# A change to a kernel

A Trainium2 kernel in raw Bass. Each change is traced through the code before it is run; then its result is given, and at the end why.

## The inputs

From the reference program:

~~~python
kernel_name = 'mk_adaln_attn_ffn_d1_seqx_r4_6756a5'
~~~

The reference program's inputs, by name, type and shape:

~~~text
x: float32 [64, 64, 512]
itok_B_0_7: int32 [64]
fside_8xS_0: float32 [8, 64]
itok_B_1_198: int32 [64]
L0_cond_weights: float32 [8, 64, 64]
L0_attn_Wq: float32 [512, 512]
L0_attn_Wk: float32 [512, 512]
L0_attn_Wv: float32 [512, 512]
L0_attn_Wo: float32 [512, 512]
L0_cond2_weights: float32 [200, 64, 64]
L0_ffn_w_up: float32 [1024, 512]
L0_ffn_w_down: float32 [512, 1024]
~~~

## The kernel

This version passes the check below. Parts that the changes do not touch are left out, as marked.

~~~python
from contextlib import ExitStack
import concourse.bass as bass
from concourse import mybir
ALU = mybir.AluOpType
ACT = mybir.ActivationFunctionType
AX = mybir.AxisListType
F32 = mybir.dt.float32
F32R = mybir.dt.float32r
BF16 = mybir.dt.bfloat16
I32 = mybir.dt.int32
RADD = bass.bass_isa.ReduceOp.add
P = 128
B, T, D = 64, 64, 512
H, DH = 16, 32
FF = 1024
NPAIR = B // 2
KC = D // P
FC = FF // P
HC = P // DH
GT = 2 * P
AHEAD = 4
MAGIC = 12582912.0
QB = 127.0
EPS = 1e-5
N_CST = H * T + P + P + HC
HALF = 2048
def adaln_attn_ffn(nc, x, idx1, bias_table, idx2, w1, wqT, wkT, wvT, woT, w2, upT, downT, cst, out):
    ctx = ExitStack()
    with ctx:
        def sb(name, shape, dt=F32):
            return ctx.enter_context(nc.sbuf_tensor(name, shape, dt))
        def sem(name):
            return ctx.enter_context(nc.semaphore(name))
        names = ["wk", "wq", "wv", "wo"]
        w_hi = {n: sb(f"{n}_hi", [P, KC, D], F32R) for n in names}
        w_lo = {n: sb(f"{n}_lo", [P, KC, D], F32R) for n in names}
        up_w = sb("up_w", [P, KC, FF], BF16)
        down_w = sb("down_w", [P, FC, D], BF16)
        cst_sb = sb("cst_sb", [P, N_CST])
# ... lines 40 to 86 left out
        ps01, ps23, ps45, ps67 = [ctx.enter_context(nc.psum_tensor(f"bank{i}{i + 1}", [P, 1024], F32)) for i in (0, 2, 4, 6)]
        bank = [ps[:, n * 512:n * 512 + 512] for ps in (ps01, ps23, ps45, ps67) for n in range(2)]
# ... lines 89 to 127 left out
        s_scale = sem("s_scale")
        s_down = sem("s_down")
        a_hhi = sem("a_hhi")
        a_qk = sem("a_qk")
        a_v = sem("a_v")
        a_exp = sem("a_exp")
        a_pt = sem("a_pt")
# ... lines 135 to 148 left out
        d_olo = sem("d_olo")
        d_x1 = sem("d_x1")
        d_colmax1 = sem("d_colmax1")
        d_max1 = sem("d_max1")
# ... lines 153 to 161 left out
        d_fly = sem("d_fly")
        d_colmax = sem("d_colmax")
        d_max2 = sem("d_max2")
        d_lim2 = sem("d_lim2")
        d_inv2 = sem("d_inv2")
        d_scale2 = sem("d_scale2")
        d_back2 = sem("d_back2")
        d_scaled = sem("d_scaled")
        d_round2 = sem("d_round2")
        d_q2t = sem("d_q2t")
        d_g = sem("d_g")
        d_out = sem("d_out")
        d_hlo1 = sem("d_hlo1")
        p_hlo = sem("p_hlo")
        p_pn = sem("p_pn")
        p_g = sem("p_g")
        p_glo = sem("p_glo")
        DOWN, WO, QK0, QK1, VAL, QK2, QK3 = range(7)
        N_STEP = NPAIR + 3
        N_JOBS = 2 * KC
        LAST_JOB = 4 * (NPAIR - 2)
        def pair(p):
            return 0 <= p < NPAIR
        def jobs_done(c, n):
            return N_JOBS + min(4 * c + n + 1, LAST_JOB)
        def next_group(c):
            return 4 * c < LAST_JOB
        def ring(c, n):
            return bank[2 + (7 * c + n) % 2]
        def cond_out(ps):
            return ps[:, :].rearrange("p (e n) -> p e n", e=2)[:, :, 0:KC * T].rearrange("p e (m t) -> p e m t", m=KC)
        def h_out(c):
            return cond_out((ps67, ps45)[c % 2] if c < AHEAD else ps01)
        pv_out = ps67[:, :].rearrange("p (b n) -> p b n", b=2)[:, :, 0:2 * P].rearrange("p b (a t) -> p b a t", a=KC // 2)
        def by_bank(t):
            return t.rearrange("p (a b) t -> p b a t", b=2)
        def by_batch(t):
            return t.rearrange("p m (e t) -> p e m t", e=2)
        def ffn_stage(n, half):
            return (late[:, :], hid[:].rearrange("p a b c -> p (a b c)"))[half]
        def ffn_half(n, half):
            return (up_w, down_w)[n][:].rearrange("p a b -> p (a b)")[:, half * HALF:(half + 1) * HALF]
        def butterflies(eng, src, dst, st, done):
            w = 1 << st
            sv = src.rearrange("p (a two w) t -> p a two w t", two=2, w=w)
            dv = dst.rearrange("p (a two w) t -> p a two w t", two=2, w=w)
            for n, op in enumerate((ALU.add, ALU.subtract)):
                eng.tensor_tensor(dv[:, :, n], sv[:, :, 0], sv[:, :, 1], op).then_inc(done, 1)
        def flat(t):
            return t[:].rearrange(("p a b -> p (a b)", "p a b c -> p (a b c)", "p a b c d -> p (a b c d)")[len(t.shape) - 3])
        STAGES = {"wk": [(k_bd, 0, KC)], "wq": [(s, 0, KC)], "wv": [(v_kd, 0, KC)], "wo": [(x1, 0, 2), (gT, 2, 3), (gT2, 3, 4)]}
        def part(w, k0, k1):
            return w[:, k0:k1, :].rearrange("p a b -> p (a b)")
        JOBS = [("wk", m) for m in range(KC)] + [("wq", m) for m in range(KC)]
        block = ctx.enter_context(nc.Block())
        def load_x(eng, p, sl):
            eng.dma_start(x_in[:, sl, :], x[bass.ds(p * P, P), :]).then_inc(s_cin1[sl], 16)
        def first_index(eng, p):
            return [eng.value_load(idx_sb[0:1, bass.ds(p * 2 + e, 1)], min_val=0, max_val=w1.shape[0] - 1) for e in range(2)]
# ... lines 221 to 231 left out
        def _(sp):
            sp.dma_start(idx_sb[0:1, 0:B], idx1.rearrange("(a n) -> a n", a=1)).then_inc(s_idx1, 16)
            sp.dma_start(idx_sb[0:1, B:2 * B], idx2.rearrange("(a n) -> a n", a=1)).then_inc(s_idx2, 16)
            def load_cond1(c, free):
                index = first_index(sp, c)
                sp.wait_ge(d_h, free)
                load_x(sp, c, c % 2)
                load_w1_bias(sp, c % 2, index)
            def load_cond2(c):
                sl = c % 2
                sp.dma_start(x_res[:, sl, :], x[bass.ds(c * P, P), :]).then_inc(s_cin2[sl], 16)
                for e in range(2):
                    b = sp.value_load(idx_sb[0:1, bass.ds(c * 2 + (e + B), 1)], min_val=0, max_val=w2.shape[0] - 1)
                    r = slice(e * T, e * T + T)
                    sp.dma_start(w2_in[r, sl, :], w2[bass.ds(b, 1)].rearrange("a c d -> (a c) d")).then_inc(s_cin2[sl], 16)
            load_x(sp, 0, 0)
            load_x(sp, 1, 1)
            sp.wait_ge(s_idx1, 16)
            load_w1_bias(sp, 0, first_index(sp, 0))
            sp.wait_ge(s_cin1[0], 80)
            sp.wait_ge(s_cin1[1], 80)
            sp.dma_start(cst_sb[:, H * T:], cst[:, H * T:]).then_inc(s_cst, 16)
            sp.dma_start(flat(pT), cst[:, 0:H * T]).then_inc(s_alibi, 16)
            for c in range(2, 6):
                load_cond1(c, c - 1)
            sp.wait_ge(s_idx2, 16)
            for c in range(2):
                load_cond2(c)
            for half in range(2):
                sp.wait_ge(s_fclip, half + 1)
                load_ffn_weight(sp, 1, half)
            for c in range(N_STEP):
                if pair(c + 6):
                    load_cond1(c + 6, c + 5)
                if pair(c - 3):
                    sp.wait_ge(d_out, c - 2)
                    sp.dma_start(out[bass.ds((c - 3) * P, P), :], out_sb[:, (c - 3) % 2, :]).then_inc(s_stored[(c - 3) % 2], 16)
                if c >= 1 and pair(c + 1):
                    sp.wait_ge(s_g, c)
                    load_cond2(c + 1)
            sp.wait_ge(s_stored[0], 16 * (NPAIR // 2))
            sp.wait_ge(s_stored[1], 16 * (NPAIR // 2))
        @block.tensor
        def _(pe):
# ... lines 276 to 283 left out
            def cond1(c):
                condition(h_out(c), x_in[:, c % 2, :], w1_in[:, c % 2, :]).then_inc(s_h, 1)
            def split_product(dst, lhs, rhs):
                parts = [(0, 0), (0, 1), (1, 0)]
                for k in range(KC):
                    for n, (a, b) in enumerate(parts):
                        mm = pe.matmul(dst, lhs(a, k), rhs(b, k), start=(k == 0 and n == 0),
                                       stop=(k == KC - 1 and n == 2))
                return mm
            def qk_job(group, job, dst):
                name, m = JOBS[job]
                w, h = (w_hi[name], w_lo[name]), (h_hi, h_lo)
                split_product(dst[:, 0:GT], lambda a, k: w[a][:, k, m * P:(m + 1) * P],
                              lambda b, k: h[b][:, group % 2, k, :]).then_inc(s_qk, 1)
            def keep_clock(n, bf, dst=bank[0]):
                for _ in range(n):
                    pe.matmul(dst, bf[:, 0:P], bf[:, 0:512], start=True, stop=True)
            def scores(c):
                pe.wait_ge(a_qk, N_JOBS + 8 * (c // 2))
                pe.wait_ge(a_kbd, c + 1)
                for m in range(KC):
                    for r in range(2):
                        rows = slice(r * T, r * T + T)
                        for e in range(2):
                            t0 = (c % 2) * P + e * T
                            dst = bank[r][e * T:e * T + T, :].rearrange("q (a h b k) -> q a b h k", a=2, h=2, b=2)
                            mm = pe.matmul(dst[:, m // 2, m % 2], qT[rows, (c // 2) % 2, m, t0:t0 + T],
                                           k_bd[rows, c % 2, m, :, e * T:e * T + T], start=True, stop=True)
                        if m == KC - 1:
                            mm.then_inc(s_s, 1)
            def qk(c, n):
                job = 4 * c + n
                if job % N_JOBS == 0:
                    pe.wait_ge(p_hlo, c + 4)
                if n == 0 and c >= 3:
                    pe.wait_ge(d_out, c - 2)
                elif n == 0 and c >= 1:
                    pe.wait_ge(a_qk, jobs_done(c - 1, 2))
                elif n == 0:
                    pe.wait_ge(a_v, 1)
                if n == 1 and c >= 1:
                    pe.wait_ge(d_x1, c)
                if n == 2:
                    pe.wait_ge(a_qk, jobs_done(c, 1))
                if n == 3:
                    pe.wait_ge(a_qk, jobs_done(c, 0))
                    pe.wait_ge(a_v, c + 1)
                qk_job(1 + job // N_JOBS, job % N_JOBS, ring(c, (QK0, QK1, QK2, QK3)[n]))
            def v_product(c):
                if c == 0:
                    pe.wait_ge(s_wlo, 3)
                elif next_group(c):
                    pe.wait_ge(a_qk, jobs_done(c, 0))
                else:
                    pe.wait_ge(d_out, c - 2)
                w, h = (w_hi["wv"], w_lo["wv"]), (h_hi, h_lo)
                t = slice((c % 2) * P, (c % 2) * P + P)
                split_product(ring(c, VAL), lambda a, k: h[a][:, (c // 2) % 2, k, t],
                              lambda b, k: w[b][:, k, :]).then_inc(s_v, 1)
            def w_total(n):
                pe.wait_ge(s_cst, 16)
                pe.wait_ge(s_fsum, 3 * n + 1)
                pe.matmul(ps_total, wsum[:, n, 5:6].broadcast_to([P, P]), had[:, 0:1], start=True, stop=True).then_inc(s_ftotal, 1)
            def turn_p(c, r):
                if r == 0 and pair(c + AHEAD):
                    pe.wait_ge(d_h, c + AHEAD + 1)
                pe.wait_ge(p_pn, 2 * c + r + 1)
                for m in range(KC):
                    j = 8 * r + 2 * m
                    mm = pe.transpose(bank[r][:, m * P:(m + 1) * P],
                                      s[:, c % 2, j:j + 2, :].rearrange("p h k -> p (h k)"), ident)
                mm.then_inc(s_pt, 1)
            def pv(c):
                if c >= 1:
                    pe.wait_ge(a_y, c)
                pe.wait_ge(a_pt, 2 * c + 2)
                for a in range(KC // 2):
                    for e in range(2):
                        n = a * P + e * T
                        for j in range(HC):
                            d = slice(j * DH, j * DH + DH)
                            for b in range(2):
                                rows = slice(b * T, b * T + T)
                                mm = pe.matmul(bank[6 + b][d, n:n + T], v_kd[rows, c % 4, e, a, d],
                                               pT[rows, j // 2, 2 * a + j % 2, e * T:e * T + T], start=True, stop=True)
                mm.then_inc(s_pv, 1)
            def o_product(c):
                if c == 0:
                    pe.wait_ge(s_wlo, 4)
                pe.wait_ge(d_olo, c + 1)
                if next_group(c):
                    pe.wait_ge(a_qk, jobs_done(c, 3))
                else:
                    pe.wait_ge(a_v, c + 1)
                w, o = (w_hi["wo"], w_lo["wo"]), (oT_hi, oT_lo)
                split_product(ring(c + 1, WO), lambda a, k: o[a][:, k, :],
                              lambda b, k: w[b][:, k, :]).then_inc(s_wo, 1)
            def cond2(c):
                pe.wait_ge(d_x1, c + 1)
                condition(cond_out(ps67), x1[:, c % 2, :], w2_in[:, c % 2, :]).then_inc(s_g, 1)
            def hadamard1(f):
                if f == 0:
                    pe.wait_ge(d_hadr, 1)
                pe.wait_ge(a_ghi, f + 1)
                pe.wait_ge(p_glo, f + 1)
                for part in (g_hi, g_lo):
                    mm = pe.matmul(bank[6], had_r[:, :], part[:].rearrange("p a b -> p (a b)"),
                                   start=part is g_hi, stop=part is g_lo)
                mm.then_inc(s_f1, 1)
            def turn_max1(f):
                pe.wait_ge(d_colmax1, f + 1)
                pe.transpose(ps_max1, y_max[:, :], ident).then_inc(s_maxt1, 1)
            def spread_scale1(f):
                pe.wait_ge(d_scale1, f + 1)
                pe.matmul(ps_scale1, sc1[:, f % 2, 3:4].broadcast_to([P, P]), ident, start=True, stop=True).then_inc(s_scale1, 1)
            def up(f, half):
                if half == 0:
                    pe.wait_ge(d_q1t, f + 1)
                if f == 0:
                    pe.wait_ge(s_fready, 2)
                for m in range(4 * half, 4 * half + 4):
                    for k in range(KC):
                        mm = pe.matmul(ps45[:, m * P:(m + 1) * P], up_w[:, k, m * P:(m + 1) * P], q1T[:, k, :],
                                       start=(k == 0), stop=(k == KC - 1))
                mm.then_inc(s_up, 1)
            def hadamard2(f, half):
                if f == 0:
                    pe.wait_ge(d_hadr, 1)
                pe.wait_ge(d_sqlo, 2 * f + half + 1)
                for part in (sq_hi, sq_lo):
                    mm = pe.matmul(bank[4 + half], had_r[:, :], part[:, 4 * half:4 * half + 4, :].rearrange("p a b -> p (a b)"),
                                   start=part is sq_hi, stop=part is sq_lo)
                mm.then_inc(s_f2, 1)
            def turn_max(f):
                pe.wait_ge(d_colmax, f + 1)
                pe.transpose(ps_max, hid_max[:, :], ident).then_inc(s_maxt, 1)
            def spread_scale(f):
                pe.wait_ge(d_scale2, f + 1)
                pe.matmul(ps_scale, sc2[:, f % 2, 4:5].broadcast_to([P, P]), ident, start=True, stop=True).then_inc(s_scale, 1)
            def down(f):
                if f == 0:
                    pe.wait_ge(s_fready, 4)
                pe.wait_ge(d_q2t, f + 1)
                if next_group(f + 2):
                    pe.wait_ge(a_qk, jobs_done(f + 2, 2))
                elif pair(f + 1):
                    pe.wait_ge(d_x1, f + 2)
                else:
                    pe.wait_ge(d_out, f - 1)
                for k in range(FC):
                    mm = pe.matmul(ring(f + 3, DOWN), q2T[:, k, :], down_w[:, k, :], start=(k == 0), stop=(k == FC - 1))
                mm.then_inc(s_down, 1)
            pe.wait_ge(s_zero, 1)
            keep_clock(27, zeros)
            def first_cond1(c):
                pe.wait_ge(s_cin1[c % 2], 80 * (c // 2 + 1))
                cond1(c)
            def next_cond1(c):
                pe.wait_ge(s_cin1[c % 2], (c // 2 + 3) * 80)
                pe.wait_ge(d_h, c + AHEAD)
                pe.wait_ge(d_alibi, 2 * c + 2)
                cond1(c + AHEAD)
            def first_job():
                for n, (w, h) in enumerate(((w_hi, h_hi), (w_lo, h_hi), (w_hi, h_lo))):
# ... lines 448 to 450 left out
                    for k in range(KC):
                        mm = pe.matmul(bank[2][:, 0:GT], w["wk"][:, k, 0:P], h[:, 0, k, :], start=(n == 0 and k == 0),
                                       stop=(n == 2 and k == KC - 1))
                mm.then_inc(s_qk, 1)
            first_cond1(0)
            first_cond1(1)
            keep_clock(7, zeros, bank[3])
            pe.wait_ge(s_wlo, 1)
            pe.wait_ge(a_hhi, 2)
            first_job()
            for job in range(1, 8):
                if job % KC == 0:
                    pe.wait_ge(s_wlo, job // KC + 1)
                if job >= 2:
                    pe.wait_ge(a_qk, job - 1)
                qk_job(0, job, bank[2 + job % 2])
                if job >= 6:
                    first_cond1(job - 4)
            for c in range(N_STEP):
                if pair(c):
                    scores(c)
                if c == 0:
                    w_total(0)
                    v_product(0)
                if pair(c - 2):
                    up(c - 2, 0)
                    up(c - 2, 1)
                if c == NPAIR + 2:
                    keep_clock(10, up_w[:, 0, :])
                if pair(c - 3):
                    down(c - 3)
                if c == NPAIR + 1:
                    keep_clock(6, up_w[:, 0, :])
                if c == 1:
                    qk(1, 0)
                if pair(c - 1):
                    o_product(c - 1)
                if pair(c - 2):
                    hadamard2(c - 2, 0)
                    hadamard2(c - 2, 1)
                if c == 1:
                    qk(1, 1)
                if pair(c - 1):
                    cond2(c - 1)
                if next_group(c) and c != 1:
                    qk(c, 0)
                    qk(c, 1)
                if pair(c + AHEAD):
                    next_cond1(c)
                if pair(c) and c > 0:
                    v_product(c)
                if c == 1:
                    w_total(1)
                if c == NPAIR:
                    keep_clock(12, up_w[:, 0, :])
                if c == NPAIR + 1:
                    keep_clock(22, up_w[:, 0, :])
                if pair(c - 2):
                    turn_max(c - 2)
                if pair(c - 1):
                    hadamard1(c - 1)
                if next_group(c):
                    qk(c, 2)
                if c == NPAIR:
                    keep_clock(6, up_w[:, 0, :])
                if pair(c - 1):
                    turn_max1(c - 1)
                if pair(c):
                    turn_p(c, 0)
                if c >= NPAIR:
                    keep_clock(5, up_w[:, 0, :])
                if pair(c - 2):
                    spread_scale(c - 2)
                if pair(c):
                    turn_p(c, 1)
                if next_group(c):
                    qk(c, 3)
                if pair(c - 1):
                    spread_scale1(c - 1)
                if pair(c):
                    pv(c)
        @block.scalar
        def _(act):
            def load_w(name, src):
                rows = src.rearrange("(k p) n -> p k n", p=P)
                for t, k0, k1 in STAGES[name]:
                    act.dma_start(flat(t).rearrange("p (k n) -> p k n", k=k1 - k0), rows[:, k0:k1, :]).then_inc(s_wraw[name], 16)
            def split_w(name):
                act.wait_ge(s_wraw[name], 16 * len(STAGES[name]))
                for t, k0, k1 in STAGES[name]:
                    ins = act.activation(part(w_hi[name], k0, k1), flat(t), ACT.Copy)
                ins.then_inc(a_whi, 1)
            def copy_hi(c):
                act.wait_ge(d_h, c + 1)
                act.activation(h_hi[:, (c // 2) % 2, :, (c % 2) * P:(c % 2) * P + P], h_sum[:, c % 2],
                               ACT.Copy).then_inc(a_hhi, 1)
            def copy_qk(count, group, job, src):
                act.wait_ge(s_qk, count)
                name, m = JOBS[job]
                act.activation((kT if name == "wk" else qT)[:, group % 2, m, :], src[:, 0:GT], ACT.Copy).then_inc(a_qk, 1)
            def copy_next_qk(c, n):
                job = 4 * c + n
                copy_qk(N_JOBS + job + 1, 1 + job // N_JOBS, job % N_JOBS, ring(c, (QK0, QK1, QK2, QK3)[n]))
            def copy_v(c):
                act.wait_ge(s_v, c + 1)
                blocks = ring(c, VAL).rearrange("t (a b n) -> t a b n", b=2, n=P)
                for e in range(2):
                    for b in range(2):
                        ins = act.activation(v_kd[b * T:b * T + T, c % 4, e], blocks[e * T:e * T + T, :, b, :], ACT.Copy)
                ins.then_inc(a_v, 1)
            def spread_k(c):
                act.wait_ge(a_qk, N_JOBS * (c // 2) + KC)
                t = slice((c % 2) * P, (c % 2) * P + P)
                for h in range(2):
                    ins = act.activation(k_bd[:, c % 2, :, h, :], kT[:, (c // 2) % 2, :, t], ACT.Copy, scale=slot_mask[:, h:h + 1])
                ins.then_inc(a_kbd, 1)
            def exp(c, half):
                act.wait_ge(d_max, 2 * c + half + 1)
                for j in range(8 * half, 8 * half + 8):
                    ins = act.activation(s[:, c % 2, j, :], s[:, c % 2, j, :], ACT.Exp, bias=srow[:, 0, j:j + 1], scale=-1.0,
                                         accum_out=srow[:, 1, j:j + 1])
                ins.then_inc(a_exp, 1)
            def copy_pt(c, r):
                act.wait_ge(s_pt, 2 * c + r + 1)
                act.activation(pT[:, r].rearrange("p a b -> p (a b)"), bank[r], ACT.Copy).then_inc(a_pt, 1)
# ... lines 576 to 578 left out
            def copy_g(c):
                act.wait_ge(s_g, c + 1)
                if c >= 1:
                    act.wait_ge(d_q1, c)
                act.activation(by_batch(gT[:]), cond_out(ps67), ACT.Copy).then_inc(a_g, 1)
            def split_g(f):
                if f == NPAIR - 1:
                    act.wait_ge(d_g, 4)
                else:
                    act.wait_ge(p_g, 4 * f + 4)
                if f >= 1:
                    act.wait_ge(s_f1, f)
                act.activation(g_hi[:], gT[:], ACT.Copy).then_inc(a_ghi, 1)
            def copy_y(f):
                act.wait_ge(s_f1, f + 1)
                act.activation(gT[:].rearrange("p a b -> p (a b)"), bank[6], ACT.Copy).then_inc(a_y, 1)
# ... lines 595 to 602 left out
            def square_hi(f, half):
                act.wait_ge(a_sq, 2 * f + half + 1)
                act.activation(half_of(sq_hi, half), half_of(sq, half), ACT.Copy).then_inc(a_sqhi, 1)
            def copy_odd(f, half):
                act.wait_ge(s_f2, 2 * f + half + 1)
                odd = ps_f2[:, 4 * half:4 * half + 4].rearrange("p (a two) t -> p a two t", two=2)[:, :, 1]
                act.activation(hid_odd[:, 2 * half:2 * half + 2, :], odd, ACT.Copy).then_inc(a_odd, 1)
            def w_abs_sum(n, half):
                act.wait_ge(s_fraw[half], 16 * (n + 1))
                act.activation(ffn_half(n, half), ffn_stage(n, half), ACT.Abs, accum_out=wsum[:, n, half:half + 1]).then_inc(a_fsum, 1)
            def w_round(n, half):
                act.wait_ge(s_fsum, 3 * n + 3)
                st = ffn_stage(n, half)
                act.activation(st, st, ACT.Copy, bias=MAGIC, scale=wsum[:, n, 4:5]).then_inc(a_fround, 1)
# ... lines 617 to 629 left out
            copy_qk(1, 0, 0, bank[2])
            load_ffn_weight(act, 0, 1)
            load_w("wo", woT)
            split_w("wv")
            for job in range(1, 4):
                copy_qk(job + 1, 0, job, bank[2 + job % 2])
            act.wait_ge(s_mask, 1)
            act.wait_ge(s_wlo, 1)
            spread_k(0)
            for job in range(4, 8):
                copy_qk(job + 1, 0, job, bank[2 + job % 2])
                if job == 6:
                    copy_hi(2)
            copy_hi(3)
            w_round(0, 0)
            w_round(0, 1)
            for c in range(N_STEP):
                if pair(c + 1):
                    spread_k(c + 1)
                if c == 2:
                    act.wait_ge(s_fclip, 3)
                if pair(c - 2):
                    relu(c - 2, 0)
                    square(c - 2, 0)
                    relu(c - 2, 1)
                    square_hi(c - 2, 0)
                    square(c - 2, 1)
                    square_hi(c - 2, 1)
                if c == 1:
                    w_abs_sum(1, 0)
                if pair(c):
                    exp(c, 0)
                if pair(c - 2):
                    copy_odd(c - 2, 0)
                    copy_odd(c - 2, 1)
                if c == 0:
                    act.wait_ge(s_wlo, 3)
                    copy_v(0)
                if c == 1:
                    copy_next_qk(1, 0)
                    copy_next_qk(1, 1)
                if pair(c - 1):
                    copy_g(c - 1)
                if next_group(c) and c != 1:
                    copy_next_qk(c, 0)
                if pair(c):
                    exp(c, 1)
                if c == 1:
                    w_abs_sum(1, 1)
                if next_group(c) and c != 1:
                    copy_next_qk(c, 1)
                if pair(c - 1):
                    split_g(c - 1)
                if pair(c) and c > 0:
                    copy_v(c)
                if c == 1:
                    w_round(1, 0)
                if pair(c - 1):
                    copy_y(c - 1)
                if pair(c + AHEAD):
                    copy_hi(c + AHEAD)
                if pair(c):
                    copy_pt(c, 0)
                    copy_pt(c, 1)
                if next_group(c):
                    copy_next_qk(c, 2)
                    copy_next_qk(c, 3)
                if pair(c):
                    copy_o(c)
                if c == 1:
                    w_round(1, 1)
        @block.vector
        def _(dve):
            dve.memset(zeros[:, 0:4 * P], 0.0).then_inc(s_zero, 1)
            def hi_part(name):
                dve.wait_ge(s_wraw[name], 16 * len(STAGES[name]))
                for t, k0, k1 in STAGES[name]:
                    dve.tensor_copy(part(w_hi[name], k0, k1), flat(t)).then_inc(d_whi, 1)
            def lo_part(name, hi_done, count):
# ... lines 709 to 712 left out
            def w_abs_sum(n, half):
                dve.wait_ge(s_fraw[half], 16 * (n + 1))
                dve.tensor_reduce(wsum[:, n, half:half + 1], ffn_stage(n, half), AX.X, ALU.add,
                                  apply_absolute_value=True).then_inc(d_fsum, 1)
            def add_bias(c):
                dve.wait_ge(s_h, c + 1)
                b = bias_in[:, c % 2, :].rearrange("p (e t) -> p e t", e=2).unsqueeze(2).broadcast_to([P, 2, KC, T])
                dve.tensor_tensor(by_batch(h_sum[:, c % 2]), h_out(c), b, ALU.add).then_inc(d_h, 1)
            def w_total(n):
                dve.wait_ge((d_fsum, a_fsum)[n], 2)
                dve.tensor_tensor(wsum[:, n, 5:6], wsum[:, n, 0:1], wsum[:, n, 1:2], ALU.add).then_inc(s_fsum, 1)
            def w_scale(n):
                dve.wait_ge(s_ftotal, n + 1)
                dve.tensor_scalar(wsum[:, n, 3:4], ps_total, 1.0 / (D * FF), EPS, ALU.mult, ALU.max).then_inc(s_fsum, 1)
                dve.wait_ge(s_fsum, 3 * n + 2)
                dve.reciprocal(wsum[:, n, 4:5], wsum[:, n, 3:4]).then_inc(s_fsum, 1)
            def clip_low(n, half):
                dve.wait_ge(a_fround, 2 * n + half + 1)
                dve.tensor_scalar(ffn_half(n, half), ffn_stage(n, half), MAGIC, -1.0, ALU.subtract, ALU.max).then_inc(s_fclip, 1)
# ... lines 732 to 736 left out
            def add_alibi(c, half):
                hs = slice(8 * half, 8 * half + 8)
                dve.wait_ge(s_s, 2 * c + half + 1)
                dve.scalar_tensor_tensor(s[:, c % 2, hs, :].rearrange("p h k -> p (h k)"), bank[half], -DH ** -0.5,
                                         alibi[:, hs, :].rearrange("p h k -> p (h k)"), ALU.mult, ALU.subtract).then_inc(d_alibi, 1)
            def row_max(c, half):
                hs = slice(8 * half, 8 * half + 8)
                dve.wait_ge(d_alibi, 2 * c + half + 1)
                dve.tensor_reduce(srow[:, 0, hs], s[:, c % 2, hs, :], AX.X, ALU.min).then_inc(d_max, 1)
            def exp_recip(c, half):
                hs = slice(8 * half, 8 * half + 8)
                dve.wait_ge(a_exp, 2 * c + half + 1)
                dve.reciprocal(srow[:, 2, hs], srow[:, 1, hs]).then_inc(d_recip, 1)
# ... lines 750 to 752 left out
            def add_x(c):
                dve.wait_ge(s_wo, c + 1)
                dve.wait_ge(s_cin2[c % 2], (c - c % 2) * 24 + 48)
                if c >= 2:
                    dve.wait_ge(d_out, c - 1)
                dve.tensor_tensor(x1[:, c % 2, :], ring(c + 1, WO), x_res[:, c % 2, :], ALU.add).then_inc(d_x1, 1)
            def col_max1(f):
                dve.wait_ge(a_y, f + 1)
                dve.tensor_reduce(y_max[:, :], gT[:].rearrange("p m t -> p t m"), AX.X, ALU.max,
                                  apply_absolute_value=True).then_inc(d_colmax1, 1)
            def max1(f):
                dve.wait_ge(s_maxt1, f + 1)
                dve.tensor_reduce(sc1[:, f % 2, 0:1], ps_max1, AX.X, ALU.max).then_inc(d_max1, 1)
            def limit1(f):
                dve.wait_ge(d_max1, f + 1)
                dve.tensor_scalar(sc1[:, f % 2, 1:2], sc1[:, f % 2, 0:1], D ** -0.5, EPS, ALU.mult, ALU.max).then_inc(d_lim1, 1)
            def invert1(f):
                dve.wait_ge(d_lim1, f + 1)
                dve.reciprocal(sc1[:, f % 2, 2:3], sc1[:, f % 2, 1:2]).then_inc(d_inv1, 1)
            def scale1(f):
                dve.wait_ge(d_inv1, f + 1)
                dve.tensor_scalar(sc1[:, f % 2, 3:4], sc1[:, f % 2, 2:3], QB, D ** -0.5, ALU.mult, ALU.mult).then_inc(d_scale1, 1)
            def back1(f):
                dve.tensor_scalar(sc1[:, f % 2, 4:5], sc1[:, f % 2, 1:2], wsum[:, 0, 3:4], 1.0 / QB, ALU.mult, ALU.mult).then_inc(d_back1, 1)
            def fold1(f):
                dve.wait_ge(d_back1, f + 1)
                dve.tensor_scalar(sc2[:, f % 2, 1:2], sc1[:, f % 2, 4:5], sc1[:, f % 2, 4:5], FF ** -0.5,
                                  ALU.mult, ALU.mult).then_inc(d_fold1, 1)
            def apply_scale1(f):
                dve.wait_ge(s_scale1, f + 1)
                dve.wait_ge(a_y, f + 1)
                dve.tensor_tensor(gT[:], gT[:], ps_scale1.unsqueeze(1).broadcast_to([P, KC, P]), ALU.mult).then_inc(d_scaled1, 1)
            def round1(f):
                dve.wait_ge(d_scaled1, f + 1)
                dve.tensor_scalar(q1[:], gT[:], MAGIC, MAGIC, ALU.add, ALU.subtract).then_inc(d_q1, 1)
            def clip1(f):
                dve.wait_ge(d_q1, f + 1)
                dve.tensor_scalar(q1T[:], q1[:], QB, -QB, ALU.min, ALU.max).then_inc(d_q1t, 1)
            def square_lo(f, half):
                dve.wait_ge(a_sqhi, 2 * f + half + 1)
                ms = slice(4 * half, 4 * half + 4)
                dve.tensor_tensor(sq_lo[:, ms, :], sq[:, ms, :], sq_hi[:, ms, :].bitcast(F32),
                                  ALU.subtract).then_inc(d_sqlo, 1)
            def fly0(f, half):
                dve.wait_ge(a_odd, 2 * f + half + 1)
                ms = slice(4 * half, 4 * half + 4)
                even = ps_f2[:, ms].rearrange("p (a two) t -> p a two t", two=2)[:, :, 0]
                dst = hid[:, 0, ms].rearrange("p (a two) t -> p a two t", two=2)
                for n, op in enumerate((ALU.add, ALU.subtract)):
                    dve.tensor_tensor(dst[:, :, n], even, hid_odd[:, 2 * half:2 * half + 2, :], op).then_inc(d_fly, 1)
            def fly1(f):
                dve.wait_ge(d_fly, 8 * f + 4)
                butterflies(dve, hid[:, 0], hid[:, 1], 1, d_fly)
            def fly2(f):
                dve.wait_ge(d_fly, 8 * f + 6)
                butterflies(dve, hid[:, 1], hid[:, 0], 2, d_fly)
            def col_max(f):
                dve.wait_ge(d_fly, 8 * f + 8)
                dve.tensor_reduce(hid_max[:, :], hid[:, 0].rearrange("p m t -> p t m"), AX.X, ALU.max,
                                  apply_absolute_value=True).then_inc(d_colmax, 1)
            def max2(f):
                dve.wait_ge(s_maxt, f + 1)
                dve.tensor_reduce(sc2[:, f % 2, 0:1], ps_max, AX.X, ALU.max).then_inc(d_max2, 1)
            def limit2(f):
                dve.wait_ge(d_fold1, f + 1)
                dve.wait_ge(d_max2, f + 1)
                dve.tensor_scalar(sc2[:, f % 2, 2:3], sc2[:, f % 2, 0:1], sc2[:, f % 2, 1:2], EPS, ALU.mult, ALU.max).then_inc(d_lim2, 1)
            def invert2(f):
                dve.wait_ge(d_lim2, f + 1)
                dve.reciprocal(sc2[:, f % 2, 3:4], sc2[:, f % 2, 2:3]).then_inc(d_inv2, 1)
            def scale2(f):
                dve.wait_ge(d_inv2, f + 1)
                dve.tensor_scalar(sc2[:, f % 2, 4:5], sc2[:, f % 2, 3:4], sc2[:, f % 2, 1:2], QB, ALU.mult, ALU.mult).then_inc(d_scale2, 1)
            def back2(f):
                dve.tensor_scalar(sc2[:, f % 2, 5:6], sc2[:, f % 2, 2:3], wsum[:, 1, 3:4], 1.0 / QB, ALU.mult, ALU.mult).then_inc(d_back2, 1)
            def apply_scale2(f):
                dve.wait_ge(s_scale, f + 1)
                dve.tensor_tensor(hid[:, 1], hid[:, 0], ps_scale.unsqueeze(1).broadcast_to([P, FC, P]), ALU.mult).then_inc(d_scaled, 1)
            def round2(f):
                dve.wait_ge(d_scaled, f + 1)
                dve.tensor_scalar(q2, hid[:, 1], MAGIC, MAGIC, ALU.add, ALU.subtract).then_inc(d_round2, 1)
            def clip2(f):
                dve.wait_ge(d_round2, f + 1)
                dve.tensor_scalar(q2T[:], q2, QB, -QB, ALU.min, ALU.max).then_inc(d_q2t, 1)
            def add_out(f):
                sl = f % 2
                dve.wait_ge(s_down, f + 1)
                dve.wait_ge(d_back2, f + 1)
                if f >= 2:
                    dve.wait_ge(s_stored[sl], (f - sl) * 8)
                dve.scalar_tensor_tensor(out_sb[:, sl, :], ring(f + 3, DOWN), sc2[:, sl, 5:6], x1[:, sl, :],
                                         ALU.mult, ALU.add).then_inc(d_out, 1)
            hi_part("wk")
            lo_part("wk", d_whi, 1)
# ... lines 847 to 853 left out
            dve.tensor_copy(had_r[:, :], had).then_inc(d_hadr, 1)
            for c in range(2, 4):
                w_abs_sum(0, c - 2)
                dve.wait_ge(p_hlo, 2)
                if c == 3:
                    dve.wait_ge(d_hlo1, 1)
                add_bias(c)
            w_total(0)
            dve.wait_ge(p_alibi, 4)
            w_scale(0)
            for c in range(N_STEP):
                if pair(c - 1):
                    split_o(c - 1)
                if pair(c):
                    add_alibi(c, 0)
                if pair(c - 3):
                    back2(c - 3)
                if pair(c - 2):
                    fold1(c - 2)
                if pair(c):
                    row_max(c, 0)
                    add_alibi(c, 1)
                if pair(c - 3):
                    add_out(c - 3)
                if pair(c):
                    row_max(c, 1)
                if c == 2:
                    clip_low(1, 1)
                if pair(c - 2):
                    square_lo(c - 2, 0)
                    square_lo(c - 2, 1)
                if pair(c - 1):
                    add_x(c - 1)
                if pair(c - 2):
                    fly0(c - 2, 0)
                    fly0(c - 2, 1)
                if c == NPAIR:
                    dve.wait_ge(a_g, c)
                    butterflies(dve, gT[:], gT2[:], 0, d_g)
                    dve.wait_ge(d_g, 2)
                    butterflies(dve, gT2[:], gT[:], 1, d_g)
                if pair(c - 2):
                    fly1(c - 2)
                    fly2(c - 2)
                if pair(c):
                    exp_recip(c, 0)
                if pair(c - 2):
                    col_max(c - 2)
                if pair(c + AHEAD) and c > 0:
                    dve.wait_ge(p_hlo, c + 3)
                    add_bias(c + AHEAD)
                if pair(c - 2):
                    max2(c - 2)
                if pair(c):
                    exp_recip(c, 1)
                if c == 0:
                    dve.wait_ge(p_hlo, c + 3)
                    add_bias(c + AHEAD)
                if c == 1:
                    w_total(1)
                    w_scale(1)
                if pair(c - 2):
                    limit2(c - 2)
                    invert2(c - 2)
                if pair(c - 1):
                    col_max1(c - 1)
                if pair(c - 2):
                    scale2(c - 2)
                if pair(c - 1):
                    max1(c - 1)
                    limit1(c - 1)
                    invert1(c - 1)
                    scale1(c - 1)
                if pair(c - 2):
                    apply_scale2(c - 2)
                if pair(c - 1):
                    apply_scale1(c - 1)
                    round1(c - 1)
                    clip1(c - 1)
                if pair(c - 2):
                    round2(c - 2)
                if pair(c - 1):
                    back1(c - 1)
                if pair(c - 2):
                    clip2(c - 2)
                if c == 0:
                    clip_low(0, 0)
                    clip_low(0, 1)
                    hi_part("wo")
                    lo_part("wo", d_whi, 4)
                if c == 1:
                    clip_high(0)
                    clip_low(1, 0)
                if c == 2:
                    clip_high(1)
        @block.gpsimd
        def _(pool):
            def split_lo(c, count=1):
                pool.wait_ge(a_hhi, c + 1)
                dst = (slice(None), (c // 2) % 2, slice(None), slice((c % 2) * P, (c % 2) * P + P))
                pool.tensor_tensor(h_lo[dst], h_sum[:, c % 2], h_hi[dst].bitcast(F32), ALU.subtract).then_inc(p_hlo, count)
            def normalize(c, half):
                hs = slice(8 * half, 8 * half + 8)
                pool.wait_ge(d_recip, 2 * c + half + 1)
                pool.tensor_tensor(s[:, c % 2, hs, :], s[:, c % 2, hs, :], srow[:, 2, hs].unsqueeze(2).broadcast_to([P, 8, T]),
                                   ALU.mult).then_inc(p_pn, 1)
            split_lo(0, 2)
            pool.wait_ge(s_cst, 16)
            pool.tensor_tensor(slot_mask[:, :], head_mask[:, 0:2], head_mask[:, 2:4], ALU.add).then_inc(s_mask, 1)
            by_half = flat(pT).rearrange("p (a b r h k) -> p r a h b k", a=2, b=2, r=2, h=2)
            pool.wait_ge(s_alibi, 16)
            for r in range(2):
                for a in range(2):
                    pool.tensor_copy(alibi[:, 8 * r + 4 * a:8 * r + 4 * a + 4, :].rearrange("p (h b) k -> p h b k", b=2),
                                     by_half[:, r, a]).then_inc(p_alibi, 1)
            split_lo(2)
            split_lo(3)
            def turn_g(f):
                pool.wait_ge(a_g, f + 1)
                butterflies(pool, gT[:], gT2[:], 0, p_g)
                pool.wait_ge(p_g, 4 * f + 2)
                butterflies(pool, gT2[:], gT[:], 1, p_g)
            def split_g_lo(f):
                pool.wait_ge(a_ghi, f + 1)
                pool.tensor_tensor(g_lo[:], gT[:], g_hi[:].bitcast(F32), ALU.subtract).then_inc(p_glo, 1)
            for c in range(N_STEP):
                if 0 <= c - 1 < NPAIR - 1:
                    turn_g(c - 1)
                if pair(c - 1):
                    split_g_lo(c - 1)
                if pair(c):
                    normalize(c, 0)
                    normalize(c, 1)
                if pair(c + AHEAD):
                    split_lo(c + AHEAD)
_ORDER = ["x", "itok_B_0_7", "fside_8xS_0", "itok_B_1_198", "L0_cond_weights", "L0_attn_Wq", "L0_attn_Wk",
          "L0_attn_Wv", "L0_attn_Wo", "L0_cond2_weights", "L0_ffn_w_up", "L0_ffn_w_down"]
_TRANSPOSED = {"L0_attn_Wq", "L0_attn_Wk", "L0_attn_Wv", "L0_attn_Wo", "L0_ffn_w_up", "L0_ffn_w_down"}
def _constants():
    import numpy as np
    slopes = 0.5 ** (np.arange(1, H + 1, dtype=np.float32) * np.float32(8.0 / H))
    q, k = np.arange(P)[:, None] % T, np.arange(T)[None, :]
    bias = np.where(k <= q, 1.0, 0.0)[:, None, :] * slopes[None, :, None] * (k - q)[:, None, :]
    bias = np.where((k <= q)[:, None, :], bias, -1e30).reshape(P, H * T)
    had = np.ones((1, 1))
    while had.shape[0] < P:
        had = np.block([[had, had], [had, -had]])
    mask = (np.arange(P)[:, None] // DH == np.arange(HC)[None, :])
    return np.concatenate([bias, had, np.eye(P), mask], axis=1).astype(np.float32)
def kernel(**inputs):
# ... lines 1004 to 1009 left out
    def give(name, a):
        arrays[name] = a
        args.append(nc.dram_tensor(name, a.shape, _mybir.dt.from_np(a.dtype), kind="ExternalInput").ap())
# ... lines 1013 to 1020 left out
    o = nc.dram_tensor("out_0_dram", (B * T, D), F32, kind="ExternalOutput").ap()
# ... lines 1022 to 1025 left out
~~~

## The check

Each version is built for the chip and then run in the instruction-level simulator with its race detector on. The run must end, and the outputs must be finite and agree with the reference within bounds. A version can fail by a data race, a semaphore race, a deadlock, NaN or inf, wrong values, a read of memory that it has not written, or a refusal by the build. The simulator fills memory that was never written with NaN and refuses most reads of bytes that still belong to an earlier tile. The race detector takes semaphore waits and drains, with what follows from them, as order. Queue order serves between TensorE's matmuls and transposes, except in the row-tile case below; on another engine it does not order a compute instruction's write after an earlier compute instruction's read, whatever the distance. It also counts as data races, when nothing orders them, two engines on one PSUM bank and 32-partition quadrant, reads included; two matmuls from different row tiles of one tiling mode into one bank and quadrant; and two Pool instructions in which different Q7 cores both read or both write the same 16 partitions, the cores being counted from each operand's start partition. A wait on an engine's compute instruction covers its earlier compute instructions. Most reads of SBUF or PSUM bytes last written under another tensor's name are refused, padding included.

## Change 1, to the kernel above

~~~diff
--- before.py
+++ after.py
@@ -176,7 +176,7 @@
         p_pn = sem("p_pn")
         p_g = sem("p_g")
         p_glo = sem("p_glo")
-        DOWN, WO, QK0, QK1, VAL, QK2, QK3 = range(7)
+        DOWN, WO, QK0, VAL, QK1, QK2, QK3 = range(7)
         N_STEP = NPAIR + 3
         N_JOBS = 2 * KC
         LAST_JOB = 4 * (NPAIR - 2)
@@ -319,23 +319,18 @@
                     pe.wait_ge(d_out, c - 2)
                 elif n == 0 and c >= 1:
                     pe.wait_ge(a_qk, jobs_done(c - 1, 2))
-                elif n == 0:
-                    pe.wait_ge(a_v, 1)
-                if n == 1 and c >= 1:
-                    pe.wait_ge(d_x1, c)
+                if n == 1:
+                    pe.wait_ge(a_qk, jobs_done(c, 0))
                 if n == 2:
+                    pe.wait_ge(a_v, c + 1)
+                if n == 3:
                     pe.wait_ge(a_qk, jobs_done(c, 1))
-                if n == 3:
-                    pe.wait_ge(a_qk, jobs_done(c, 0))
-                    pe.wait_ge(a_v, c + 1)
                 qk_job(1 + job // N_JOBS, job % N_JOBS, ring(c, (QK0, QK1, QK2, QK3)[n]))
             def v_product(c):
                 if c == 0:
                     pe.wait_ge(s_wlo, 3)
-                elif next_group(c):
-                    pe.wait_ge(a_qk, jobs_done(c, 0))
                 else:
-                    pe.wait_ge(d_out, c - 2)
+                    pe.wait_ge(d_x1, c)
                 w, h = (w_hi["wv"], w_lo["wv"]), (h_hi, h_lo)
                 t = slice((c % 2) * P, (c % 2) * P + P)
                 split_product(ring(c, VAL), lambda a, k: h[a][:, (c // 2) % 2, k, t],
@@ -374,7 +369,7 @@
                 if next_group(c):
                     pe.wait_ge(a_qk, jobs_done(c, 3))
                 else:
-                    pe.wait_ge(a_v, c + 1)
+                    pe.wait_ge(d_out, c - 2)
                 w, o = (w_hi["wo"], w_lo["wo"]), (oT_hi, oT_lo)
                 split_product(ring(c + 1, WO), lambda a, k: o[a][:, k, :],
                               lambda b, k: w[b][:, k, :]).then_inc(s_wo, 1)
@@ -426,6 +421,8 @@
                 pe.wait_ge(d_q2t, f + 1)
                 if next_group(f + 2):
                     pe.wait_ge(a_qk, jobs_done(f + 2, 2))
+                elif pair(f + 2):
+                    pe.wait_ge(a_v, f + 3)
                 elif pair(f + 1):
                     pe.wait_ge(d_x1, f + 2)
                 else:
@@ -489,46 +486,48 @@
                     hadamard2(c - 2, 0)
                     hadamard2(c - 2, 1)
                 if c == 1:
-                    qk(1, 1)
+                    next_cond1(1)
+                    v_product(1)
                 if pair(c - 1):
                     cond2(c - 1)
                 if next_group(c) and c != 1:
                     qk(c, 0)
+                if pair(c + AHEAD) and c != 1:
+                    next_cond1(c)
+                if pair(c) and c > 1:
+                    v_product(c)
+                if next_group(c):
                     qk(c, 1)
-                if pair(c + AHEAD):
-                    next_cond1(c)
-                if pair(c) and c > 0:
-                    v_product(c)
                 if c == 1:
                     w_total(1)
                 if c == NPAIR:
                     keep_clock(12, up_w[:, 0, :])
-                if c == NPAIR + 1:
-                    keep_clock(22, up_w[:, 0, :])
-                if pair(c - 2):
-                    turn_max(c - 2)
+                if pair(c):
+                    turn_p(c, 0)
                 if pair(c - 1):
                     hadamard1(c - 1)
                 if next_group(c):
                     qk(c, 2)
+                if c == NPAIR + 1:
+                    keep_clock(22, up_w[:, 0, :])
+                if pair(c):
+                    turn_p(c, 1)
+                if pair(c - 2):
+                    turn_max(c - 2)
                 if c == NPAIR:
                     keep_clock(6, up_w[:, 0, :])
                 if pair(c - 1):
                     turn_max1(c - 1)
-                if pair(c):
-                    turn_p(c, 0)
+                if next_group(c):
+                    qk(c, 3)
                 if c >= NPAIR:
                     keep_clock(5, up_w[:, 0, :])
+                if pair(c - 1):
+                    spread_scale1(c - 1)
+                if pair(c):
+                    pv(c)
                 if pair(c - 2):
                     spread_scale(c - 2)
-                if pair(c):
-                    turn_p(c, 1)
-                if next_group(c):
-                    qk(c, 3)
-                if pair(c - 1):
-                    spread_scale1(c - 1)
-                if pair(c):
-                    pv(c)
         @block.scalar
         def _(act):
             def load_w(name, src):
@@ -644,8 +643,6 @@
             w_round(0, 0)
             w_round(0, 1)
             for c in range(N_STEP):
-                if pair(c + 1):
-                    spread_k(c + 1)
                 if c == 2:
                     act.wait_ge(s_fclip, 3)
                 if pair(c - 2):
@@ -661,33 +658,35 @@
                     exp(c, 0)
                 if pair(c - 2):
                     copy_odd(c - 2, 0)
-                    copy_odd(c - 2, 1)
                 if c == 0:
                     act.wait_ge(s_wlo, 3)
                     copy_v(0)
                 if c == 1:
                     copy_next_qk(1, 0)
-                    copy_next_qk(1, 1)
                 if pair(c - 1):
                     copy_g(c - 1)
+                if pair(c - 2):
+                    copy_odd(c - 2, 1)
                 if next_group(c) and c != 1:
                     copy_next_qk(c, 0)
                 if pair(c):
                     exp(c, 1)
                 if c == 1:
                     w_abs_sum(1, 1)
-                if next_group(c) and c != 1:
-                    copy_next_qk(c, 1)
                 if pair(c - 1):
                     split_g(c - 1)
                 if pair(c) and c > 0:
                     copy_v(c)
+                if pair(c - 1):
+                    copy_y(c - 1)
+                if next_group(c):
+                    copy_next_qk(c, 1)
                 if c == 1:
                     w_round(1, 0)
-                if pair(c - 1):
-                    copy_y(c - 1)
                 if pair(c + AHEAD):
                     copy_hi(c + AHEAD)
+                if pair(c + 1):
+                    spread_k(c + 1)
                 if pair(c):
                     copy_pt(c, 0)
                     copy_pt(c, 1)
@@ -868,22 +867,26 @@
                     add_alibi(c, 0)
                 if pair(c - 3):
                     back2(c - 3)
-                if pair(c - 2):
-                    fold1(c - 2)
                 if pair(c):
                     row_max(c, 0)
                     add_alibi(c, 1)
+                    if c < 3:
+                        row_max(c, 1)
+                if c == 2:
+                    clip_low(1, 1)
+                if pair(c - 2):
+                    square_lo(c - 2, 0)
+                    square_lo(c - 2, 1)
                 if pair(c - 3):
                     add_out(c - 3)
-                if pair(c):
+                if pair(c - 2):
+                    back1(c - 2)
+                if pair(c - 1):
+                    add_x(c - 1)
+                if pair(c):
+                    exp_recip(c, 0)
+                if pair(c) and c >= 3:
                     row_max(c, 1)
-                if c == 2:
-                    clip_low(1, 1)
-                if pair(c - 2):
-                    square_lo(c - 2, 0)
-                    square_lo(c - 2, 1)
-                if pair(c - 1):
-                    add_x(c - 1)
                 if pair(c - 2):
                     fly0(c - 2, 0)
                     fly0(c - 2, 1)
@@ -892,49 +895,48 @@
                     butterflies(dve, gT[:], gT2[:], 0, d_g)
                     dve.wait_ge(d_g, 2)
                     butterflies(dve, gT2[:], gT[:], 1, d_g)
-                if pair(c - 2):
-                    fly1(c - 2)
-                    fly2(c - 2)
-                if pair(c):
-                    exp_recip(c, 0)
-                if pair(c - 2):
-                    col_max(c - 2)
                 if pair(c + AHEAD) and c > 0:
                     dve.wait_ge(p_hlo, c + 3)
                     add_bias(c + AHEAD)
                 if pair(c - 2):
-                    max2(c - 2)
+                    fly1(c - 2)
+                    fold1(c - 2)
+                    fly2(c - 2)
                 if pair(c):
                     exp_recip(c, 1)
+                if pair(c - 2):
+                    col_max(c - 2)
                 if c == 0:
                     dve.wait_ge(p_hlo, c + 3)
                     add_bias(c + AHEAD)
                 if c == 1:
                     w_total(1)
                     w_scale(1)
+                if pair(c - 1):
+                    col_max1(c - 1)
+                if pair(c - 2):
+                    max2(c - 2)
+                if pair(c - 1):
+                    max1(c - 1)
                 if pair(c - 2):
                     limit2(c - 2)
-                    invert2(c - 2)
-                if pair(c - 1):
-                    col_max1(c - 1)
-                if pair(c - 2):
-                    scale2(c - 2)
-                if pair(c - 1):
-                    max1(c - 1)
+                if pair(c - 1):
                     limit1(c - 1)
                     invert1(c - 1)
+                if pair(c - 2):
+                    invert2(c - 2)
+                if pair(c - 1):
                     scale1(c - 1)
                 if pair(c - 2):
-                    apply_scale2(c - 2)
+                    scale2(c - 2)
                 if pair(c - 1):
                     apply_scale1(c - 1)
                     round1(c - 1)
                     clip1(c - 1)
                 if pair(c - 2):
+                    apply_scale2(c - 2)
+                if pair(c - 2):
                     round2(c - 2)
-                if pair(c - 1):
-                    back1(c - 1)
-                if pair(c - 2):
                     clip2(c - 2)
                 if c == 0:
                     clip_low(0, 0)
@@ -977,12 +979,13 @@
                 pool.wait_ge(a_ghi, f + 1)
                 pool.tensor_tensor(g_lo[:], gT[:], g_hi[:].bitcast(F32), ALU.subtract).then_inc(p_glo, 1)
             for c in range(N_STEP):
+                if pair(c):
+                    normalize(c, 0)
                 if 0 <= c - 1 < NPAIR - 1:
                     turn_g(c - 1)
                 if pair(c - 1):
                     split_g_lo(c - 1)
                 if pair(c):
-                    normalize(c, 0)
                     normalize(c, 1)
                 if pair(c + AHEAD):
                     split_lo(c + AHEAD)
~~~

### Trace

1. The hunks, in order.
- Ring numbering: VAL becomes 3 and QK1 becomes 4, on banks 2/3.
- `qk`, `v_product`, `o_product`, `down`: waits on `a_v`, `a_qk`, `d_x1`, `d_out` change.
- PE loop: `next_cond1(1)` and `v_product(1)` move; `turn_p` moves before `hadamard1` and `turn_max`; `spread_scale(c-2)` moves behind `pv(c)`.
- ACT loop: `spread_k`, `copy_odd(.,1)`, `copy_y`, `copy_next_qk(c,1)` move.
- DVE loop: `fold1`, `back1`, `row_max(c,1)`, `add_out`, `exp_recip`, `add_bias`, `max2`, `col_max1` move; `apply_scale2(c-2)` moves behind `clip1(c-1)`.
- Pool loop: `normalize(c,0)` moves before `turn_g`.

2. Ring at c=0. `ring(c, n)` is `bank[2 + (7 * c + n) % 2]`: QK0 bank 2, VAL bank 3, QK1 bank 2, QK2 bank 3, QK3 bank 2. Does `v_product(0)` hit job 7 in bank 3? `scores(0)` waits `a_qk` 8, so jobs 6 and 7 are copied. That also covers `qk(0,0)`, which lost its `a_v` wait. `qk(0,1)` waits 9, `qk(0,2)` waits `a_v` 1, `qk(0,3)` waits 10. Each is the previous user of its bank.

3. Ring at c=1. `qk(1,0)` takes bank 3 and waits `jobs_done(0,2)` = 11, the QK2 copy. WO takes bank 2 and waits 12. `v_product(1)` takes bank 2 and waits `d_x1` 1, the reader of WO. `qk(1,1)` takes bank 3 and waits 13. `qk(1,2)` takes bank 2 and waits `a_v` 2; `qk(1,3)` takes bank 3 and waits 14. A middle trip c=4: DOWN bank 2 after QK2(3) (`down(1)` waits `jobs_done(3,2)`), WO bank 3 after QK3(3), QK0 bank 2 after `d_out` 2, VAL bank 3 after `d_x1` 4. These hold.

4. Ring tail. Groups end at c = 29 (`LAST_JOB` = 120). At c=31, DOWN (f=28) waits `a_v` 31, the value in the same bank at c=30; WO waits `d_out` 28 from `o_product(30)`, the down product at c=30; VAL waits `d_x1` 31. At c=32 DOWN waits `a_v` 32, and at c=33 `d_x1` 32, the WO of c=32 in that bank. Consistent.

5. Is there a cycle? `v_product(c)` needs `add_x(c-1)`, which needs `s_wo` and `add_out(c-3)`; both products are earlier on PE. `turn_p(c,0)` needs `d_h` c+5, whose product `next_cond1(c)` is earlier. `exp_recip(c,0)` before `row_max(c,1)` needs only `exp(c,0)`, which precedes `exp(c,1)` on ACT. `turn_p(c,1)` needs `normalize(c,1)`, behind `turn_g(c-1)`, which needs `copy_g`, whose `cond2` is earlier on PE. No cycle appears in these edges.

6. Moved small operations. `back1(c-2)` runs one trip later but before `fold1(c-2)`, which waits `d_back1`; its `sc1` slot is (c-2)%2, while this trip's `limit1(c-1)` writes the other slot. `add_x(c-1)` waits `d_out` c-2, and `add_out(c-3)` is ahead of it on DVE. `spread_k(c+1)` reads the `kT` slot `((c+1)//2)%2`. For even c, this trip's key copies write the other slot; for odd c this trip writes only queries. The next trip's key copies come after it, so the move changes nothing there.

7. `apply_scale2` and its bank. `ps_scale`'s definition is in a left-out part. The passing order bounds it, since PE writes all 128 partitions there and DVE reads them. In the old order `spread_scale(c-2)` stands between `turn_p(c,0)` and `turn_p(c,1)`.
- Bank 0: `copy_pt(c,0)` reads it on ACT, with no `a_pt` wait ahead of `spread_scale`.
- Bank 1: `turn_p(c,1)` writes it after waiting only `p_pn`, which hangs on `exp_recip`, ahead of the old `apply_scale2`.
- Banks 6 and 7: `pv(c)` follows, waiting `a_y` and `a_pt`, neither behind `apply_scale2`.
- Banks 2 and 3: `qk(c,2)` precedes in alternating banks and its ACT copy is not waited for, so either bank clashes at one parity.
Banks 4 and 5 remain. There the old order can work: `fly0` is finished by `d_scale2`, and a later writer is `up(c-1)`.

8. What ordered `up` after the scale read? `up` has `if half == 0: pe.wait_ge(d_q1t, f + 1)` and writes `ps45[:, m * P:(m + 1) * P]` for m 0 to 7, all of banks 4 and 5. Formerly `apply_scale2(c-2)` came before `apply_scale1(c-1)`, `round1` and `clip1(c-1)`, so `d_q1t` = c covered it. Now DVE runs `clip1(c-1)` and only then `apply_scale2(c-2)`, which reads `ps_scale` and increments `d_scaled`. The wait covers instructions up to `clip1` and no further.

9. First trip by hand: at c=2, `clip1(1)` takes `d_q1t` to 2, then `apply_scale2(0)` reads `ps_scale`. At c=3 PE runs `scores(3)`, then `up(1,0)` waiting `d_q1t` 2, then `up(1,1)` with no wait. Can `scores(3)` supply the missing edge? It waits `a_qk` 16 and `a_kbd` 4. `a_kbd` 4 is `spread_k(3)` at ACT trip 2, behind `copy_hi(6)`, which waits `d_h` 7; `add_bias(6)` stands before `apply_scale2(0)` on DVE. `a_qk` 16 is a copy of earlier products. For c=2, `d_scale2` 1 on PE precedes the read as well. Nothing on PE waits on `d_scaled` 1 or later from DVE before `up(1,·)`: `down(0)`, which waits `d_q2t` 1, comes after `up(1,·)` in the loop.

10. So `up(1,·)` writes banks 4 and 5 while DVE may read `ps_scale` in one of them. The Trainium skill's PSUM page says a TensorE write with a VectorE read in one bank and quadrant collides whatever the columns. Middle trip c=10: `up(9)` waits `d_q1t` 10, with `apply_scale2(7)` behind `clip1(8)`. The last such pair is `up(31)` at c=33 against `apply_scale2(30)` of c=32. The edge is missing throughout.

11. Remaining places, briefly. `turn_max1(c-1)` waits `d_colmax1`, and `col_max1` now precedes `max2(c-2)`, which reads `ps_max`. If `ps_max` and `ps_max1` share a bank that is a second conflict; their places are left out, so it stays open. No new operand type appears, and space does not grow.

12. Weighing: the ring renumbering and its waits trace clean, and no deadlock or unwritten read was found. The lost order between `apply_scale2(c-2)` and `up(c-1)` on banks 4/5 exists on every schedule. The bank follows by elimination, not from a printed line. The forecast is that the race detector reports a PSUM conflict there.

Verdict before the run: it fails with a data race (chance of passing: 10 in 100).

### Result

The version failed with a data race.

~~~text
PsumBankConflict: PSUM bank conflict (core 0): PE WRITE(bank45) and the earlier DVE READ(bank45) both use PSUM bank 5, partitions 0-31, and nothing orders them: the earlier instruction is DVE instruction #90 and engine PE is only synchronized with DVE instructions through #89.
Prior Instruction I-12467 : DVE TensorTensor wait:S[s_scale]>=1 out=[dt.float32@hid_set+1024:[[2048, 128], [1, 1024]]] in=[dt.float32@hid_set:[[2048, 128], [1, 1024]], dt.float32@bank45_set+640:[[1024, 128], [0, 8], [1, 128]]] op=AluOpType.mult  update:S[d_scaled]++1
Current Instruction I-3149 :  PE Matmult out=[dt.float32@bank45_set+512:[[1024, 128], [1, 128]]] in=[dt.bfloat16@q1T_set:[[512, 128], [1, 128]], dt.bfloat16@up_w_set+512:[[4096, 128], [1, 128]]] start_tensor_calc=True stop_tensor_calc=False tile_size=(128, 128) tile_position=(0, 0) 
~~~

## Trying a fix

Steps 8 to 10 found it: DVE #90 is `apply_scale2(0)` reading `bank45` at 640, PE synchronized through #89; the PE write at 512 is `up(1, 1)`, m = 4, bank 5. A repair must make `up(f, 1)` wait for `d_scaled` f, keeping the new order.

~~~diff
--- before.py
+++ after.py
@@ -397,4 +397,6 @@
                 if f == 0:
                     pe.wait_ge(s_fready, 2)
+                if half == 1 and f >= 1:
+                    pe.wait_ge(d_scaled, f)
                 for m in range(4 * half, 4 * half + 4):
                     for k in range(KC):
~~~

`d_scaled` rises once per `apply_scale2`, so count f covers the read for f - 1, up to f = 31. Half 0 writes only bank 4, outside this read. No cycle: `spread_scale(f - 1)` precedes `up(f, 1)` on PE. The open `ps_max`/`ps_max1` question of step 11 would likely have shown already in trip 2. The main risk is a later fault in trips from 3 on or in the tail, though ring counts there trace clean. Chance of passing: 84 in 100.

The patched version passed the check.

The run confirms the cause: with `up(f, 1)` held for `d_scaled` f, the conflict is gone and none follows, though the patched version was not run on a chip. The patch cures the fault and undoes no line of the change. It gives up the overlap of `up(f, 1)` with `apply_scale2(f - 1)`, while `up(f, 0)` gains no wait. The try's "must" is too strict: a wait for count f of `d_round2` or `d_q2t`, whose instructions follow `apply_scale2(f - 1)` on DVE in the same trip, would order the read too. Its remark on `ps_max` and `ps_max1` rests on left-out lines, since their banks are not printed.

## Why change 1 failed

A TensorE write and a VectorE read in one PSUM bank and quadrant collide even at disjoint columns, by the check's rule and the Trainium skill's PSUM page. Before the change, `apply_scale2` stood ahead of `clip1` on DVE, so the wait on `d_q1t` covered the read. The skill gives status 1004 and wrong data read when they overlap, so a chip is exposed too (not run).

The trace in hindsight. The verdict was right. Steps 8 and 9 decided it, from the DVE order and the missing PE edge. Step 1 puts `turn_p` before `hadamard1`, which holds only for `turn_p(c, 0)`; `turn_p(c, 1)` still follows `hadamard1`. Step 10 is false in one place: for c=10 it pairs "`up(9)` waits `d_q1t` 10, with `apply_scale2(7)` behind `clip1(8)`". The read that `up(9)` leaves unordered is `apply_scale2(8)`, behind `clip1(9)`; `apply_scale2(7)` comes before `clip1(9)` and is covered by `d_q1t` 10.

Step 7 placed `ps_scale` by elimination, since its definition is left out. The message confirms it and narrows it to bank 5, so of the two halves of `up` only half 1 conflicts with this read. Step 11's doubt about `ps_max` and `ps_max1` rested on left-out lines; the patched version keeps the same order there and passes, so the check has no objection.

To carry over. When a PSUM read moves behind the instruction whose semaphore gates that bank's next writer, check whether any wait on the writer's engine up to that write, with what follows from it, still covers the read, separately for each bank and quadrant it writes.
